# A change to a kernel

A Trainium2 kernel in raw Bass. Each change is traced through the code before it is run; then its result is given, and at the end why.

## The inputs

From the reference program:

~~~python
kernel_name = 'mk_vit_tower_cls_d2_tok_img768_r4_66144b'
~~~

The reference program's inputs, by name, type and shape:

~~~text
x: float32 [32, 3, 64, 64]
cls_tok: float32 [1, 1, 192]
L0_tok_W: float32 [192, 768]
L0_tok_b: float32 [192]
L0_attn_w_qkv: float32 [192, 576]
L0_attn_b_qkv: float32 [576]
L0_attn_w_l: float32 [12, 12]
L0_attn_b_l: float32 [12]
L0_attn_w_w: float32 [12, 12]
L0_attn_b_w: float32 [12]
L0_attn_w_proj: float32 [192, 192]
L0_attn_b_proj: float32 [192]
L0_ffn_norm_scale: float32 [192]
L0_ffn_gate_w: float32 [16, 192]
L0_ffn_gate_b: float32 [16]
L0_ffn_mlp1_w: float32 [16, 768, 192]
L0_ffn_mlp1_b: float32 [16, 768]
L0_ffn_mlp2_w: float32 [16, 192, 384]
L0_ffn_mlp2_b: float32 [16, 192]
L1_attn_Wb: float32 [192, 192]
L1_attn_bb: float32 [192]
L1_attn_Wd: float32 [192, 1]
L1_attn_bd: float32 [1]
L1_attn_Wi: float32 [192, 192]
L1_attn_bi: float32 [192]
L1_attn_gamma: float32 [192]
L1_attn_beta: float32 [192]
L1_ffn_router_w: float32 [192, 8]
L1_ffn_wi: float32 [8, 192, 768]
L1_ffn_wo: float32 [8, 768, 192]
~~~

## The kernel

This version passes the check below. Parts that the changes do not touch are left out, as marked.

~~~python
from contextlib import ExitStack
import concourse.bass as bass
from concourse import mybir
F32 = mybir.dt.float32
F32R = mybir.dt.float32r
ALU = mybir.AluOpType
ACT = mybir.ActivationFunctionType
AX_X = mybir.AxisListType.X
IMAGES, PATCHES, DIM = 32, 16, 192
SEQ = PATCHES + 1
TOKENS = IMAGES * SEQ
IMG_TILE = 7
TILE = IMG_TILE * SEQ
NTILES = -(-IMAGES // IMG_TILE)
TILE_IMGS = [min(IMG_TILE, IMAGES - IMG_TILE * i) for i in range(NTILES)]
ROWS = [n * SEQ for n in TILE_IMGS]
HALF = TOKENS // 2
KA, KB = 128, DIM - 128
PIX = 768
PIXC = PIX // 128
HEADS, HDIM = 12, 16
HG = HEADS // 2
HROWS = HG * SEQ
HD = HG * HDIM
# ... lines 25 to 29 left out
NBLK = DIM // 3
LIMIT = 7.0
EPS = 1e-5
# ... lines 33 to 36 left out
def layout(blocks):
    at, out = 0, {}
# ... lines 39 to 45 left out
PK2, PK2_COLS = layout([
    ("scale", DIM), ("gate_a", E0), ("gate_b", E0), ("gb", E0), ("b1", E0 * 6),
    ("wall_a", 7 * NBLK), ("wall_b", 7 * NBLK), ("ball", 7), ("gamma", DIM), ("beta", DIM),
    ("sel", NBLK), ("rout_a", E1), ("rout_b", E1)])
RW, RW_COLS = layout([
    ("ones", 128), ("bv", DIM), ("bw", HEADS * SEQ), ("b2", DIM)])
def build(nc, xp, tokw, rows, pk1, pk2, w0, w1, out):
    ctx = ExitStack()
    with ctx:
        def sb(name, shape, dt=F32, stack=ctx):
            return stack.enter_context(nc.sbuf_tensor(name, shape, dt))
        def sem(name):
            return ctx.enter_context(nc.semaphore(name))
        pk2_sb = sb("pk2_sb", [128, PK2_COLS])
        rows_sb = sb("rows_sb", [16, RW_COLS])
        ident = sb("ident", [128, 128])
        h = sb("h", [128, NTILES, DIM])
        xn = sb("xn", [128, NTILES, DIM])
        xw = sb("xw", [128, NTILES, DIM])
        xt = sb("xt", [128, 2, TOKENS])
        stats = sb("stats", [128, NTILES, 6])
# ... lines 67 to 73 stand in the diff
        grec = sb("grec", [128, NTILES])
        gexp = sb("gexp", [128, NTILES, E0])
        top8 = sb("top8", [128, NTILES, 8])
        above = sb("above", [128, NTILES, E0])
# ... lines 78 to 83 left out
        eps_col, half_pi_col = eps_t[:, 0:1], hpi_t[:, 0:1]
# ... lines 85 to 95 left out
        pk1_sb = sb("pk1_sb", [128, PK1_COLS], stack=early)
# ... lines 97 to 108 left out
        wmix = sb("wmix", [128, 2, HG * 2, SEQ], stack=early)
# ... lines 110 to 113 left out
        bvec = sb("bvec", [128, 3, HALF], stack=scan)
# ... lines 115 to 121 left out
        dec = sb("dec", [128, HALF], stack=scan)
# ... lines 123 to 129 left out
        rmat = sb("rmat", [128, SEQ, 3, 4, IMAGES // 2], stack=scan)
# ... lines 131 to 142 left out
        ps = ctx.enter_context(nc.psum_tensor("ps", [128, 8, 512], F32))
# ... lines 144 to 146 left out
        def p2(name, r=128):
            a, n = PK2[name]
            return pk2_sb[0:r, a:a + n]
# ... lines 150 to 154 left out
        tokw_in, rows_in, pk1_in, pk2_in, ident_in = (sem(n) for n in ("tokw_in", "rows_in", "pk1_in", "pk2_in", "ident_in"))
        xp_in = [sem(f"xp_in{i}") for i in range(NTILES)]
        cleared = sem("cleared")
        tok_mm, h0_ready = sem("tok_mm"), sem("h0_ready")
        ln = [dict(step=sem(f"ln{k}_step"), mean=sem(f"ln{k}_mean"), sd=sem(f"ln{k}_sd"),
                   xn=sem(f"ln{k}_xn")) for k in range(5)]
        tr = [dict(mm=sem(f"tr{k}_mm"), act=sem(f"tr{k}_act"), dve=sem(f"tr{k}_dve")) for k in range(5)]
        qk_mm, q_ready, k_ready, v_mm, v_ready = (sem(n) for n in ("qk_mm", "q_ready", "k_ready", "v_mm", "v_ready"))
# ... lines 163 to 166 left out
        wmix_ready, mix_mm, abd_ready, proj_mm, h1_ready = (
            sem(n) for n in ("wmix_ready", "mix_mm", "abd_ready", "proj_mm", "h1_ready"))
        ssq_ready, rms_sd, rms_rs, t_ready = (sem(n) for n in ("ssq_ready", "rms_sd", "rms_rs", "t_ready"))
# ... lines 170 to 174 left out
        b1_ready, hx_ready, hb_ready, bw_in = (sem(n) for n in ("b1_ready", "hx_ready", "hb_ready", "bw_in"))
# ... lines 176 to 180 left out
        wall_mm, bvec_ready, dec_ready, inj_ready = (sem(n) for n in ("wall_mm", "bvec_ready", "dec_ready", "inj_ready"))
        nsq_ready, norm_ready, ang_ready, sin_ready, rot_step, wq_ready = (
            sem(n) for n in ("nsq_ready", "norm_ready", "ang_ready", "sin_ready", "rot_step", "wq_ready"))
        scan_step = [sem(f"scan_step{k}") for k in range(2)]
        base2_ready, hz_act, hz_dve, ht_mm, ht_ready, h3_ready = (
            sem(n) for n in ("base2_ready", "hz_act", "hz_dve", "ht_mm", "ht_ready", "h3_ready"))
        stored = sem("stored")
# ... lines 188 to 193 stand in the diff
            dict(E=E1, C=C1, W2=W2C1, dram=w1, s=moe[1]),
        ]
        def periods(eng, n_experts, period):
            period(0, 0, 0, 0, True, True)
# ... lines 198 to 204 left out
        block = ctx.enter_context(nc.Block())
        @block.sync
        def _(sp):
            sp.dma_start(tokw_sb[:], tokw.rearrange("p (c d) -> p c d", d=DIM)).then_inc(tokw_in, 16)
# ... lines 209 to 216 stand in the diff
            def load2(layer, dram, e, k):
                n = layer["W2"]
                sp.dma_start(raw2[k][:, 0:n], dram[bass.ds(e, 1), :, 2 * W1C:2 * W1C + n].rearrange("a p c -> (a p) c"))\
                  .then_inc(layer["s"]["raw2"][k], 16)
            for n, layer in enumerate(LAYERS):
                s = layer["s"]
                for k in range(2):
                    if n:
                        sp.wait_ge(LAYERS[0]["s"]["w1_hi"], 2 * (E0 - 1 + k))
                        sp.wait_ge(LAYERS[0]["s"]["w1_lo"], 2 * (E0 - 1 + k))
                    load1(layer, layer["dram"], k, k)
                    if n:
                        sp.wait_ge(LAYERS[0]["s"]["w2_hi"], E0 - 1 + k)
                        sp.wait_ge(LAYERS[0]["s"]["w2_lo"], E0 - 1 + k)
                    load2(layer, layer["dram"], k, k)
                with sp.Fori(0, layer["E"] // 2 - 1) as i:
                    for k in range(2):
                        sp.wait_ge(s["w1_hi"], 4 * i + 2 * k + 2)
                        sp.wait_ge(s["w1_lo"], 4 * i + 2 * k + 2)
                        load1(layer, layer["dram"], 2 * i + 2 + k, k)
                        sp.wait_ge(s["w2_hi"], 2 * i + k + 1)
                        sp.wait_ge(s["w2_lo"], 2 * i + k + 1)
                        load2(layer, layer["dram"], 2 * i + 2 + k, k)
            for i in range(NTILES):
                sp.wait_ge(moe[1]["y"], NTILES * (E1 - 1) + i + 1)
                sp.dma_start(out[tile_cols(i), :], h[0:ROWS[i], i, :]).then_inc(stored, 16)
            sp.wait_ge(stored, 16 * NTILES)
# ... lines 244 to 256 stand in the diff
                act.activation(xt[:, 0, 0:4 * TILE].rearrange("p (t c) -> p t c", t=4),
                               ps[:, b0, :].rearrange("p (t c) -> p t c", t=4)[:, :, 0:TILE], ACT.Copy)\
                   .then_inc(tr[k]["act"], 1)
                act.activation(xt[:, 0, 4 * TILE:TOKENS], ps[:, b0 + 2, 0:ROWS[4]], ACT.Copy).then_inc(tr[k]["act"], 1)
                act.activation(xt[0:n, 1, 4 * TILE:TOKENS], ps[0:n, b0 + 2, 128:128 + ROWS[4]], ACT.Copy)\
                   .then_inc(tr[k]["act"], 1)
            def split_x(k, t):
                act.wait_ge(tr[t]["act"], 3)
                act.wait_ge(tr[t]["dve"], 1)
                act.activation(xa_hi[:], xt[:, 0, :], ACT.Copy).then_inc(xhi[k], 1)
                act.activation(xb_hi[:], xt[:, 1, :], ACT.Copy).then_inc(xhi[k], 1)
                act.activation(xb_hl[0:64, :], xt[0:64, 1, :], ACT.Copy).then_inc(xhi[k], 1)
            def split_w1(layer, e, k, pair, reused):
                s = layer["s"]
                act.wait_ge(s["raw1"][k], 16 * pair + 16)
                if reused:
                    act.wait_ge(s["up"], 6 * e - 6)
                for a in (0, W1C):
                    act.activation(w1_hi[k][:, a:a + W1C], raw1[k][:, a:a + W1C], ACT.Copy).then_inc(s["w1_hi"], 1)
# ... lines 276 to 283 left out
            act.wait_ge(pk1_in, 16)
            for c in range(2):
                act.wait_ge(qk_mm, 2 * c + 2)
                act.activation(k_sb[0:HD, c, :].rearrange("p (a b) -> p a b", a=2), ps[0:HD, 4 * c + 2:4 * c + 4, 0:HALF],
                               ACT.Identity, bias=p1("bqk")[0:HD, 2 + c:3 + c]).then_inc(k_ready, 1)
# ... lines 289 to 296 left out
            def mixed_out(n):
                act.wait_ge(lg_mm, n + 1)
                at = QUARTERS[n]
                act.activation(lg[0:HROWS, at, :], ps[0:HROWS, 4 + at, 0:HALF], ACT.Identity,
                               bias=p1("bl")[0:HROWS, at // 2:at // 2 + 1]).then_inc(lg_ready, 1)
            def exp_scores(n):
                act.wait_ge(lg_shift, n + 1)
                act.activation(prob[0:HROWS, QUARTERS[n], :], lg[0:HROWS, QUARTERS[n], :], ACT.Exp).then_inc(exp_ready, 1)
# ... lines 305 to 312 left out
            mixed_out(2)
            mixed_out(3)
            exp_scores(2)
            exp_scores(3)
# ... lines 317 to 325 stand in the diff
                act.wait_ge(rt[k]["shift"], 1)
                act.activation(gexp[:, :, 0:E], gexp[:, :, 0:E], ACT.Exp).then_inc(rt[k]["exp"], 1)
            def period0(p, k, pair, age, has_up, has_next):
                layer, s = LAYERS[0], moe[0]
                def linear(j):
# ... lines 331 to 334 left out
                    act.activation(lin[:, j, :].rearrange("p (a b) -> p a b", a=2), ps[:, slot:slot + 2, 0:HALF],
                                   ACT.Identity, bias=b1x[:, bass.ds(6 * p + 3 + j, 1)]).then_inc(s["lin"], 1)
# ... lines 337 to 355 left out
                if has_next:
                    split_w1(layer, p + 2, k, pair + 1, True)
                if not has_up:
# ... lines 359 to 361 left out
                    act.activation(comb_t[:, 4, 0:ROWS[4]], ps[0:E0, 4, 0:ROWS[4]], ACT.Copy).then_inc(ct_ready, 1)
                if has_up:
                    split_w2(layer, p, k, pair, age > 1)
                    high(2, p, k)
            exps(0, E0)
# ... lines 367 to 391 stand in the diff
            for c in range(3):
                act.activation(hz[0:64, c, 0:HALF].rearrange(halves, t=SEQ),
                               hs[0:64, :, c, :].rearrange("p t b -> p b t"), ACT.Copy).then_inc(hz_act, 1)
            for i, r in enumerate(ROWS):
                act.wait_ge(ht_mm, i + 1)
                act.activation(xw[0:r, i, :].rearrange("p (b c) -> p c b", c=3),
                               ps[0:r, i, 0:DIM].rearrange("p (c b) -> p c b", c=3), ACT.Copy).then_inc(ht_ready, 1)
            root(3)
            root(4)
            evac_transposed(4, 5, 128)
            split_x(1, 4)
            def period1(p, k, pair, age, has_up, has_next):
                layer, s = LAYERS[1], moe[1]
# ... lines 405 to 413 left out
                if has_next:
                    split_w1(layer, p + 2, k, pair + 1, True)
# ... lines 416 to 418 left out
        @block.gpsimd
        def _(pool):
            pool.memset(eps_t[:], EPS).then_inc(cleared, 1)
# ... lines 422 to 428 stand in the diff
                s = layer["s"]
                if reused:
                    pool.wait_ge(s["up"], 6 * e - 6)
                for n, a in enumerate((0, W1C)):
                    pool.wait_ge(s["w1_hi"], 2 * e + n + 1)
                    pool.tensor_tensor(w1_lo[k][:, a:a + W1C], raw1[k][:, a:a + W1C], w1_hi[k][:, a:a + W1C].bitcast(F32),
                                       ALU.subtract).then_inc(s["w1_lo"], 1)
            def low_w2(layer, e, k, pair, reused):
# ... lines 437 to 440 left out
                pool.tensor_tensor(w2_lo[k][:, 0:n], raw2[k][:, 0:n], w2_hi[k][:, 0:n].bitcast(F32), ALU.subtract)\
                    .then_inc(s["w2_lo"], 1)
            def make_period(layer):
                def period(p, k, pair, age, has_up, has_next):
                    if has_next:
                        low_w1(layer, p + 2, k, pair + 1, True)
# ... lines 447 to 449 left out
            pool.wait_ge(pk1_in, 16)
            pool.wait_ge(ln[0]["xn"], NTILES)
            for i, r in enumerate(ROWS):
                pool.tensor_tensor(h[0:r, i, :], h[0:r, i, :], p1("bp", r), ALU.add).then_inc(hb_ready, 1)
            low_w1(LAYERS[0], 0, 0, 0, False)
            low_w1(LAYERS[0], 1, 1, 0, False)
            pool.wait_ge(ln[1]["xn"], NTILES)
# ... lines 457 to 464 stand in the diff
            for i, r in enumerate(ROWS):
                pool.tensor_tensor(h[0:r, i, :], h[0:r, i, :], xn[0:r, i, :], ALU.add).then_inc(hx_ready, 1)
                pool.wait_ge(hx_ready, NTILES + 2 + i)
                pool.tensor_tensor(h[0:r, i, :], h[0:r, i, :], p2("beta", r), ALU.add).then_inc(base2_ready, 1)
            pool.wait_ge(rot_step, DQ_STEP)
# ... lines 470 to 475 stand in the diff
            def row_stats(k, src, ready):
                s = ln[k]
                for i, r in enumerate(ROWS):
                    ready(i)
                    dve.bn_stats(stats[0:r, i, :], src[0:r, i, :]).then_inc(s["step"], 1)
                for i, r in enumerate(ROWS):
                    dve.wait_ge(s["step"], i + 1)
                    dve.bn_aggr(mv[0:r, i, :], stats[0:r, i, :]).then_inc(s["mean"], 1)
            def layer_norm(k, src, ready):
                s = ln[k]
                row_stats(k, src, ready)
# ... lines 487 to 496 stand in the diff
            def evac_transposed(k, b0, n=KB):
                dve.wait_ge(tr[k]["mm"], NTILES)
                dve.tensor_copy(xt[0:n, 1, 0:4 * TILE].rearrange("p (t c) -> p t c", t=4),
                                ps[0:n, b0 + 1, :].rearrange("p (t c) -> p t c", t=4)[:, :, 0:TILE]).then_inc(tr[k]["dve"], 1)
            def split_x(k):
                dve.wait_ge(xhi[k], 1)
                dve.tensor_tensor(xa_lo[:], xt[:, 0, :], xa_hi[:].bitcast(F32), ALU.subtract).then_inc(xlo[k], 1)
                dve.wait_ge(xhi[k], 2)
                dve.tensor_tensor(xb_hl[64:128, :], xt[64:128, 1, :], xb_hi[64:128, :].bitcast(F32), ALU.subtract)\
                   .then_inc(xlo[k], 1)
            def router(k, E, top, on_probs):
                s, n = rt[k], [0]
                def step(ins):
                    n[0] += 1
                    ins.then_inc(s["step"], 1)
# ... lines 512 to 521 left out
                def logits():
                    dve.wait_ge(s["mm"], NTILES)
                    bank = ps[:, 6, 0:NTILES * E].rearrange("p (t e) -> p t e", e=E)
                    for tiles, m in ((slice(0, 4), TILE), (slice(4, 5), ROWS[4])):
                        n[0] += 1
                        if k == 0:
                            dve.tensor_tensor(gl[0:m, tiles, 0:E], bank[0:m, tiles, :], p2("gb", m).unsqueeze(1)
                                              .to_broadcast([m, tiles.stop - tiles.start, E]), ALU.add).then_inc(s["step"], 1)
                        else:
                            dve.tensor_copy(gl[0:m, tiles, 0:E], bank[0:m, tiles, :]).then_inc(s["step"], 1)
                    dve.wait_ge(s["step"], n[0])
                    step(dve.tensor_reduce(gmax[:], g, AX_X, ALU.max))
                    dve.tensor_tensor(x, g, each(gmax[:]), ALU.subtract).then_inc(s["shift"], 1)
# ... lines 535 to 548 left out
                def places(d0, d1):
                    d = d0
                    while d < d1:
# ... lines 552 to 555 left out
                        step(dve.tensor_tensor(b[:, :, d:E], a[:, :, d:E], a[:, :, 0:E - d], ALU.add))
                        d *= 2
                def weights():
                    place = same[(E.bit_length() - 1) % 2][:, :, 0:E]
                    step(dve.tensor_tensor(place, place, each(count[:]), ALU.add))
                    step(dve.scalar_tensor_tensor(place, place, float(top), equal[:, :, 0:E], ALU.is_le, ALU.mult))
                    step(dve.tensor_tensor(place, place, above[:, :, 0:E], ALU.add))
                    if not on_probs:
                        dve.wait_ge(s["exp"], 1)
                    last = dve.tensor_tensor(c, place, x, ALU.mult)
                    if not on_probs:
                        step(last)
                        normalize(c)
                        last = dve.tensor_tensor(c, c, each(grec[:]), ALU.mult)
# ... lines 570 to 580 stand in the diff
                dve.wait_ge(qk_mm, 2 * c + 1)
                dve.tensor_scalar(q_sb[0:HD, c, :].rearrange("p (a b) -> p a b", a=2), ps[0:HD, 4 * c:4 * c + 2, 0:HALF],
                                  p1("bqk")[0:HD, c:c + 1], HDIM ** -0.5, ALU.add, ALU.mult).then_inc(q_ready, 1)
            for c in range(2):
                dve.wait_ge(q_ready, c + 1)
                for g in range(HG):
                    dve.tensor_scalar(qd[0:HD, c, :, g * SEQ:(g + 1) * SEQ], q_sb[0:HD, c, :].rearrange("p (b n) -> p b n", n=SEQ),
                                      p1("head")[0:HD, g:g + 1], None, ALU.mult).then_inc(qd_ready, 1)
            delta = p1("delta", HROWS).unsqueeze(1).to_broadcast([HROWS, 2 * HEADS, SEQ])
            for mix, name, ready in ((lmix, "wl", lmix_ready), (wmix, "ww", wmix_ready)):
                dve.tensor_tensor(mix[0:HROWS].rearrange("p a g n -> p (a g) n"),
                                  p1(name, HROWS).unsqueeze(2).to_broadcast([HROWS, 2 * HEADS, SEQ]), delta, ALU.mult)\
                   .then_inc(ready, 1)
            by_image = [HROWS, IMAGES // 2, SEQ]
            def shift(n):
                at = QUARTERS[n]
                x = lg[0:HROWS, at, :].rearrange("p (b m) -> p b m", m=SEQ)
                dve.wait_ge(lg_ready, n + 1)
                dve.tensor_reduce(smax[0:HROWS, at, :], x, AX_X, ALU.max).then_inc(smax_ready, 1)
# ... lines 600 to 602 left out
            def normalize_probs(n):
                at = QUARTERS[n]
                y = prob[0:HROWS, at, :].rearrange("p (b m) -> p b m", m=SEQ)
                dve.wait_ge(exp_ready, n + 1)
                dve.tensor_reduce(ssum[0:HROWS, at, :], y, AX_X, ALU.add).then_inc(ssum_ready, 1)
                dve.wait_ge(ssum_ready, n + 1)
                dve.reciprocal(srec[0:HROWS, at, :], ssum[0:HROWS, at, :]).then_inc(srec_ready, 1)
# ... lines 610 to 620 left out
            for i, r in enumerate(ROWS):
# ... lines 622 to 625 left out
                by = [r, HEADS, ni, SEQ]
                dve.tensor_tensor(abd[i % 2][0:r, :, 0:r].rearrange("p g (b n) -> p g b n", n=SEQ),
                                  ps[0:r, 4 + i % 2, 0:HEADS * SEQ].rearrange("p (g n) -> p g n", n=SEQ).unsqueeze(2)
                                  .to_broadcast(by),
# ... lines 630 to 647 stand in the diff
            dve.tensor_copy(b1v[:, :, 0:C0], p2b[:, :, 0:C0]).then_inc(b1_ready, 1)
            dve.tensor_scalar(b1v[:, :, C0:6], p2b[:, :, C0:6], 1.0, None, ALU.add).then_inc(b1_ready, 1)
            evac_transposed(2, 0, 128)
            split_x(0)
            def add_expert(s, p, k, i, age):
                r = ROWS[i]
# ... lines 654 to 656 left out
                dve.scalar_tensor_tensor(h[0:r, i, :], ps[0:r, DOWN_BANKS[i], 0:DIM], comb[0:r, i, bass.ds(p - 1, 1)],
                                         h[0:r, i, :], ALU.mult, ALU.add).then_inc(s["y"], 1)
            def bias_rows():
                dve.wait_ge(moe[0]["y"], NTILES * (E0 - 1))
                for i, r in enumerate(ROWS):
                    dve.wait_ge(b2_mm, i + 1)
                    dve.tensor_tensor(h[0:r, i, :], ps[0:r, BIAS_BANKS[i], 0:DIM], h[0:r, i, :], ALU.add)\
# ... lines 664 to 666 left out
            def period0(p, k, pair, age, has_up, has_next):
                s = moe[0]
                def gate(j):
# ... lines 670 to 673 left out
                    dve.tensor_scalar(glu[:, j, :].rearrange("p (a b) -> p a b", a=2), ps[:, slot:slot + 2, 0:HALF],
                                      b1x[:, bass.ds(6 * p + j, 1)], LIMIT, ALU.add, ALU.min).then_inc(s["glu"], 1)
# ... lines 676 to 679 left out
                def value(j):
# ... lines 681 to 684 left out
                    dve.tensor_tensor(aval[:, j, :], gact[:, j, :], lin[:, j, :], ALU.mult).then_inc(s["aval"], 1)
# ... lines 686 to 691 left out
                def add(i):
# ... lines 693 to 720 left out
                add(2)
                if has_up:
                    value(2)
                add(3)
                add(4)
# ... lines 726 to 729 left out
            layer_norm(2, h, lambda i: dve.wait_ge(moe[0]["y"], NTILES * (E0 - 1) + i + 1))
            evac_transposed(3, 5)
            n = [0]
            def part(ins):
                n[0] += 1
                ins.then_inc(rot_step, 1)
            def step(ins):
# ... lines 737 to 743 stand in the diff
            dve.wait_ge(norm_ready, 1)
            step(dve.tensor_scalar(norm[:], norm[:], 1e-8, None, ALU.max))
            part(dve.tensor_scalar(turns[:], norm[:], 0.25 / PI, MAGIC, ALU.mult, ALU.add))
            step(dve.tensor_scalar(half_ang[:], norm[:], 0.5, None, ALU.mult))
            step(dve.tensor_scalar(turns[:], turns[:], MAGIC, None, ALU.subtract))
            step(dve.scalar_tensor_tensor(half_ang[:], turns[:], -TWO_PI_HI, half_ang[:], ALU.mult, ALU.add))
            step(dve.scalar_tensor_tensor(half_ang[:], turns[:], -TWO_PI_LO, half_ang[:], ALU.mult, ALU.add))
            dve.tensor_scalar(half_ang[:], half_ang[:], 3.1415925, -3.1415925, ALU.min, ALU.max).then_inc(ang_ready, 1)
            dve.wait_ge(ang_ready, 1)
            dve.scalar_tensor_tensor(habs[:], half_ang[:], -1.0, half_ang[:], ALU.mult, ALU.max).then_inc(ang_ready, 1)
            step(dve.reciprocal(rnorm[:], norm[:]))
            part(dve.tensor_tensor(bun[:, 0, :], bvec[:, 2, :], rnorm[:], ALU.mult))
# ... lines 756 to 762 stand in the diff
            step(dve.scalar_tensor_tensor(dq[:], qv[:], 2.0, d2, ALU.mult, ALU.mult))
            assert n[0] == DQ_STEP
            part(dve.tensor_tensor(qq[:], dq[:], qv[:], ALU.mult))
            part(dve.tensor_tensor(qx[:, 0:2, :], dq[:, 0:2, :], qv[:, 1:3, :], ALU.mult))
            part(dve.tensor_tensor(qx[:, 2, :], dq[:, 0, :], qv[:, 2, :], ALU.mult))
            dve.wait_ge(rot_step, DQ_STEP + 1)
            step(dve.tensor_tensor(bsq[:], d2, qq[:], ALU.subtract))
            def entry(o, c):
                return rmat[:, :, o, c, :].rearrange("p t b -> p b t")
            def by_image(ap):
                return ap.rearrange("p (b t) -> p b t", t=SEQ)
            for o, (a, b) in enumerate(((1, 2), (2, 0), (0, 1))):
                part(dve.tensor_tensor(entry(o, o), by_image(bsq[:, a, :]), by_image(qq[:, b, :]), ALU.subtract))
            dve.wait_ge(wq_ready, 1)
# ... lines 777 to 783 stand in the diff
                for chain in range(2):
                    im = slice(chain * QI, (chain + 1) * QI)
                    if t > 1:
                        dve.wait_ge(scan_step[chain], 2 * t - 2)
                    dve.tensor_tensor(prod[:, :, :, im], rmat[:, t, :, :, im], hs[:, t - 1, :, im].unsqueeze(1)
                                      .to_broadcast([128, 3, 4, QI]), ALU.mult).then_inc(scan_step[chain], 1)
                for chain in range(2):
                    im = slice(chain * QI, (chain + 1) * QI)
                    dve.wait_ge(scan_step[chain], 2 * t - 1)
                    dve.tensor_reduce(hs[:, t, 0:3, im], prod[:, :, :, im].rearrange("p o c b -> p o b c"), AX_X, ALU.add)\
                       .then_inc(scan_step[chain], 1)
            for chain in range(2):
                dve.wait_ge(scan_step[chain], 2 * SEQ - 2)
# ... lines 797 to 800 left out
            row_stats(3, xw, lambda i: dve.wait_ge(ht_ready, i + 1))
            for i, r in enumerate(ROWS):
                dve.wait_ge(ln[3]["mean"], i + 1)
                dve.scalar_tensor_tensor(xw[0:r, i, :], xw[0:r, i, :], mv[0:r, i, 0:1], p2("gamma", r), ALU.subtract,
                                         ALU.mult).then_inc(t_ready, 1)
            dve.wait_ge(ln[3]["sd"], 1)
            dve.reciprocal(rstd[:], sd[:]).then_inc(ln[3]["step"], 1)
            dve.wait_ge(ln[3]["step"], NTILES + 1)
# ... lines 809 to 813 left out
            layer_norm(4, h, lambda i: dve.wait_ge(h3_ready, i + 1))
# ... lines 815 to 817 left out
            def period1(p, k, pair, age, has_up, has_next):
                s = moe[1]
                for j in range(C1):
                    if has_up:
# ... lines 822 to 825 left out
                        dve.scalar_tensor_tensor(hid_lo[k][:, j, :].rearrange("p (a b) -> p a b", a=2),
                                                 ps[:, slot:slot + 2, 0:HALF], 0.0,
                                                 hid_hi[k][:, j, :].bitcast(F32).rearrange("p (a b) -> p a b", a=2),
                                                 ALU.max, ALU.subtract).then_inc(s["hid_lo"], 1)
# ... lines 830 to 845 left out
        def _(pe):
            def transposes(k, src, ready, b0, twice):
                for i, r in enumerate(ROWS):
# ... lines 849 to 852 left out
                    ins = pe.transpose(ps[0:KB, b, c:c + r], src[0:r, i, 128:DIM], ident[0:r, 0:r])
                    if twice:
                        ins = pe.matmul(ps[KB:128, b, c:c + r], src[0:r, i, 128:DIM], ident[0:r, 0:r], start=True,
                                        stop=True, skip_group_check=True)
                    ins.then_inc(tr[k]["mm"], 1)
# ... lines 858 to 860 left out
            def group(dst, pairs):
                for n, (a, b) in enumerate(pairs):
                    ins = pe.matmul(dst, a, b, start=(n == 0), stop=(n == len(pairs) - 1), skip_group_check=True)
                return ins
            pe.wait_ge(tokw_in, 16)
            for i, r in enumerate(ROWS):
                pe.wait_ge(xp_in[i], 16)
                a = PIXC * TILE * i
                group(ps[0:r, i, 0:DIM], [(xp_sb[:, a + c * r:a + (c + 1) * r], tokw_sb[:, c, :]) for c in range(PIXC)])\
                    .then_inc(tok_mm, 1)
            pe.wait_ge(ident_in, 16)
            transposes(0, xn, lambda i: pe.wait_ge(ln[0]["xn"], i + 1), 5, False)
            xt_ready(0)
            pe.wait_ge(pk1_in, 16)
            for n, (c, which) in enumerate(((0, 0), (0, 1), (1, 0), (1, 1))):
                w0_ = which * DIM + c * HD
                for kc, (name, kk) in enumerate((("wqkv_a", KA), ("wqkv_b", KB))):
                    for hh in range(2):
                        ins = pe.matmul(ps[0:HD, 2 * n + hh, 0:HALF], p1(name, kk)[:, w0_:w0_ + HD],
                                        xt[0:kk, kc, hh * HALF:(hh + 1) * HALF], start=(kc == 0), stop=(kc == 1),
                                        skip_group_check=True)
                ins.then_inc(qk_mm, 1)
            for i, r in enumerate(ROWS):
                pe.wait_ge(q_ready, (1, 1, 1, 1, 2)[i])
                pe.wait_ge(k_ready, (0, 0, 1, 1, 1)[i]) if i >= 2 else None
                group(ps[0:r, i, 0:DIM], [
                    (rw("ones")[:, 0:r], rw("bv")),
                    (xt[0:KA, 0, tile_cols(i)], p1("wqkv_a")[:, 2 * DIM:3 * DIM]),
                    (xt[0:KB, 1, tile_cols(i)], p1("wqkv_b", KB)[:, 2 * DIM:3 * DIM])]).then_inc(v_mm, 1)
            pe.wait_ge(v_ready, NTILES)
            pe.wait_ge(k_ready, 2)
            def scores(n):
                hf, ih = QUARTERS[n] // 2, QUARTERS[n] % 2
                pe.wait_ge(qd_ready, (hf + 1) * HG)
                for b in range(IMAGES // 2):
                    img = ih * (IMAGES // 2) + b
                    ins = pe.matmul(ps[0:HROWS, QUARTERS[n], b * SEQ:(b + 1) * SEQ], qd[0:HD, hf, img, :],
                                    k_sb[0:HD, hf, img * SEQ:(img + 1) * SEQ], start=True, stop=True, skip_group_check=True)
                ins.then_inc(sc_mm, 1)
            def mix_scores(n):
# ... lines 901 to 903 left out
                group(ps[0:HROWS, 4 + QUARTERS[n], 0:HALF], [
                    (lmix[0:HROWS, hf, gh * HG:(gh + 1) * HG].rearrange("p g n -> p (g n)"), sco[0:HROWS, 2 * hf + ih, :])
# ... lines 906 to 910 left out
            mix_scores(1)
            scores(3)
            mix_scores(2)
# ... lines 914 to 920 stand in the diff
                pe.wait_ge(prob_ready, 4)
                if i >= 2:
                    pe.wait_ge(abd_ready, i - 1)
                pairs = []
                for hf, K in ((0, HROWS + 1), (1, HROWS)):
                    both = prob[0:K, 2 * hf:2 * hf + 2, :].rearrange("p a b -> p (a b)")
                    pairs.append((both[:, tile_cols(i)], wmix[0:K, hf].rearrange("p g n -> p (g n)")))
                group(ps[0:r, 4 + i % 2, 0:HEADS * SEQ], pairs).then_inc(mix_mm, 1)
            def attend(i):
                r = ROWS[i]
                pe.wait_ge(abd_ready, i + 1)
                for q in range(HEADS // 2):
                    at = 32 * (q % 4)
                    b, c = (q // 4, 128 * i) if i < 4 else (2, 128 * (q // 4))
                    ins = group(ps[at:at + 32, b, c:c + r],
                                [(v_pad[0:r, i, g, :], abd[i % 2][0:r, g, 0:r]) for g in (2 * q, 2 * q + 1)])
                ins.then_inc(tr[1]["mm"], 1)
# ... lines 938 to 943 left out
            for i, r in enumerate(ROWS):
                group(ps[0:r, 3 + i, 0:DIM], [
                    (xt[0:KA, 0, tile_cols(i)], p1("wp_a")),
                    (xt[0:KB, 1, tile_cols(i)], p1("wp_b", KB))]).then_inc(proj_mm, 1)
            transposes(2, xw, lambda i: pe.wait_ge(t_ready, i + 1), 0, True)
            xt_ready(2)
            pe.wait_ge(pk2_in, 16)
            pe.wait_ge(h1_ready, NTILES)
            for i, r in enumerate(ROWS):
                group(ps[0:r, 6, i * E0:(i + 1) * E0], [
                    (xt[0:KA, 0, tile_cols(i)], p2("gate_a")),
                    (xt[0:KB, 1, tile_cols(i)], p2("gate_b", KB))]).then_inc(rt[0]["mm"], 1)
            def up(layer, p, k, age):
# ... lines 957 to 960 left out
                for j in range(6):
# ... lines 962 to 977 left out
                    for n, (w, x) in enumerate(parts):
                        for hh in range(2):
                            ins = pe.matmul(ps[:, slot + hh, 0:HALF], w, x[:, hh * HALF:(hh + 1) * HALF], start=(n == 0),
                                            stop=(n == len(parts) - 1), skip_group_check=True)
                    ins.then_inc(s["up"], 1)
            def down(layer, p, k, age, has_up):
# ... lines 984 to 987 left out
                for i, r in enumerate(ROWS):
# ... lines 989 to 1000 left out
                    group(ps[0:r, DOWN_BANKS[i], 0:DIM], pairs).then_inc(s["down"], 1)
# ... lines 1002 to 1015 left out
            def bias_rows():
# ... lines 1017 to 1019 left out
                for i, r in enumerate(ROWS):
# ... lines 1021 to 1023 left out
                for i, r in enumerate(ROWS):
                    if i >= 3:
                        pe.wait_ge(base_ready, i - 2)
                    pe.matmul(ps[0:r, BIAS_BANKS[i], 0:DIM], comb_t[:, i, 0:r], rw("b2", E0), start=True, stop=True)\
                      .then_inc(b2_mm, 1)
            x_split(0)
# ... lines 1030 to 1046 stand in the diff
                    at = ps[0:r, i, c * NBLK:(c + 1) * NBLK]
                    if b <= HALF:
                        ins = pe.transpose(at, hz[0:64, c, a:b], ident[0:64, 0:64])
                    elif a >= HALF:
                        ins = pe.transpose(at, hz[64:128, c, a:b], ident[64:128, 64:128])
                    else:
                        ins = pe.matmul(at, hz[:, c, a:b], p2("sel"), start=True, stop=True, skip_group_check=True)
                ins.then_inc(ht_mm, 1)
            transposes(4, xn, lambda i: pe.wait_ge(ln[4]["xn"], i + 1), 5, True)
            xt_ready(4)
            for i, r in enumerate(ROWS):
                group(ps[0:r, 6, i * E1:(i + 1) * E1], [
                    (xt[0:KA, 0, tile_cols(i)], p2("rout_a")),
                    (xt[0:KB, 1, tile_cols(i)], p2("rout_b", KB))]).then_inc(rt[1]["mm"], 1)
            x_split(1)
            periods(pe, E1, make_period(LAYERS[1], rt[1], lambda: None))
def lay_out(a):
# ... lines 1064 to 1072 left out
        for name, (at, width) in where.items():
# ... lines 1074 to 1084 left out
    tokb[0:TILE:SEQ] = a["cls_tok"].reshape(DIM)
    tokw = np.concatenate([tokw, tokb], axis=1)
    bqkv = a["L0_attn_b_qkv"]
    rows = pack(RW, RW_COLS, {
        "ones": np.ones((1, 128), np.float32), "bv": bqkv[None, 2 * DIM:],
        "bw": np.repeat(a["L0_attn_b_w"], SEQ)[None], "b2": a["L0_ffn_mlp2_b"]}, 16)
    wqkv_a, wqkv_b = ab(a["L0_attn_w_qkv"])
    wp_a, wp_b = ab(a["L0_attn_w_proj"])
    wl, ww = (np.repeat(a[name].reshape(2, HG, HEADS), SEQ, axis=1) for name in ("L0_attn_w_l", "L0_attn_w_w"))
    at = np.arange(HROWS)
    pk1 = pack(PK1, PK1_COLS, {
        "ident": np.eye(128, dtype=np.float32), "wqkv_a": wqkv_a, "wqkv_b": wqkv_b,
        "bqk": bqkv[0:2 * DIM].reshape(4, HD).T, "wl": np.concatenate([wl[0], wl[1]], axis=1),
        "head": (np.arange(HD)[:, None] // HDIM == np.arange(HG)).astype(np.float32),
        "bl": np.repeat(a["L0_attn_b_l"].reshape(2, HG), SEQ, axis=1).T, "ww": np.concatenate([ww[0], ww[1]], axis=1),
        "delta": (at[:, None] % SEQ == np.arange(SEQ)).astype(np.float32),
        "mask": (np.arange(TILE)[:, None] // SEQ == np.arange(IMG_TILE)).astype(np.float32),
# ... lines 1102 to 1109 stand in the diff
    rout_a, rout_b = ab(a["L1_ffn_router_w"])
    b1 = a["L0_ffn_mlp1_b"].reshape(E0, F0, 2).transpose(0, 2, 1).reshape(E0 * 6, 128).T
    pk2 = pack(PK2, PK2_COLS, {
        "scale": every_row(a["L0_ffn_norm_scale"]), "gamma": every_row(a["L1_attn_gamma"]), "beta": every_row(a["L1_attn_beta"]),
        "gate_a": gate_a, "gate_b": gate_b, "gb": np.broadcast_to(a["L0_ffn_gate_b"], (128, E0)), "b1": b1,
        "wall_a": wall_a, "wall_b": wall_b,
        "ball": np.concatenate([ball, ball]), "sel": np.concatenate([np.eye(NBLK, dtype=np.float32)] * 2),
        "rout_a": rout_a, "rout_b": rout_b})
    def expert_blocks(first, second):
        E, C = first.shape[0], second.shape[1] // 128
        tail = first[:, KA:DIM]
        second = second.reshape(E, C, 128, DIM).transpose(0, 2, 1, 3).reshape(E, 128, C * DIM)
        return np.concatenate([first[:, 0:KA], np.concatenate([tail, tail], axis=1), second], axis=2)
# ... lines 1123 to 1125 left out
    return {"xp": xp, "tokw": tokw, "rows": rows, "pk1": pk1, "pk2": pk2, "w0": w0, "w1": w1}
# ... lines 1127 to 1140 left out
~~~

## The check

Each version is built for the chip and then run in the instruction-level simulator with its race detector on. The run must end, and the outputs must be finite and agree with the reference within bounds. A version can fail by a data race, a semaphore race, a deadlock, NaN or inf, wrong values, a read of memory that it has not written, or a refusal by the build. The simulator fills memory that was never written with NaN and refuses most reads of bytes that still belong to an earlier tile.

## Change 1, to the kernel above

~~~diff
--- before.py
+++ after.py
@@ -67,7 +67,9 @@
         mv = sb("mv", [128, NTILES, 2])
         sd = sb("sd", [128, NTILES])
         rstd = sb("rstd", [128, NTILES])
-        ssq = sb("ssq", [128, NTILES])
+        squares = sb("squares", [128, 2, NTILES])
+        roots = sb("roots", [128, 2, NTILES])
+        rroots = sb("rroots", [128, 2, NTILES])
         gl = sb("gl", [128, NTILES, E0])
         gmax = sb("gmax", [128, NTILES])
         gsum = sb("gsum", [128, NTILES])
@@ -188,6 +190,7 @@
         DOWN_BANKS = (0, 1, 2, 6, 7)
         BIAS_BANKS = (5, 3, 4, 5, 3)
         QUARTERS = (0, 2, 1, 3)
+        CLEARED = 7
         DQ_STEP = 15
         LAYERS = [
             dict(E=E0, C=C0, W2=W2C0, dram=w0, s=moe[0]),
@@ -209,8 +212,11 @@
             for i in range(NTILES):
                 cols = slice(PIXC * TILE * i, PIXC * (TILE * i + ROWS[i]))
                 sp.dma_start(xp_sb[:, cols], xp[:, cols]).then_inc(xp_in[i], 16)
-                if i == 0:
-                    sp.dma_start(rows_sb[:], rows).then_inc(rows_in, 16)
+            sp.dma_start(pk1_sb[:], pk1).then_inc(pk1_in, 16)
+            sp.dma_start(rows_sb[:], rows).then_inc(rows_in, 16)
+            sp.dma_start(wmix[HROWS:HROWS + 1, 0].rearrange("p g n -> p (g n)"),
+                         rows[0:1, RW["bw"][0]:RW["bw"][0] + HEADS * SEQ]).then_inc(bw_in, 16)
+            sp.dma_start(pk2_sb[:], pk2).then_inc(pk2_in, 16)
             def load1(layer, dram, e, k):
                 sp.dma_start(raw1[k][:], dram[bass.ds(e, 1), :, 0:2 * W1C].rearrange("a p c -> (a p) c"))\
                   .then_inc(layer["s"]["raw1"][k], 16)
@@ -244,13 +250,9 @@
         @block.scalar
         def _(act):
             act.dma_start(ident[:], pk1[:, 0:128]).then_inc(ident_in, 16)
-            act.dma_start(pk1_sb[:], pk1).then_inc(pk1_in, 16)
-            act.dma_start(pk2_sb[:], pk2).then_inc(pk2_in, 16)
-            act.dma_start(wmix[HROWS:HROWS + 1, 0].rearrange("p g n -> p (g n)"),
-                          rows[0:1, RW["bw"][0]:RW["bw"][0] + HEADS * SEQ]).then_inc(bw_in, 16)
             def root(k):
                 act.wait_ge(ln[k]["mean"], NTILES)
-                act.wait_ge(cleared, 8)
+                act.wait_ge(cleared, CLEARED)
                 act.activation(sd[:], mv[:, :, 1], ACT.Sqrt, bias=eps_col).then_inc(ln[k]["sd"], 1)
             def evac_transposed(k, b0, n=KB):
                 act.wait_ge(tr[k]["mm"], NTILES)
@@ -317,9 +319,9 @@
             split_w1(LAYERS[0], 0, 0, 0, False)
             split_w1(LAYERS[0], 1, 1, 0, False)
             evac_transposed(1, 0)
-            root(1)
-            act.wait_ge(ssq_ready, 2)
-            act.activation(sd[:], ssq[:], ACT.Sqrt, bias=eps_col).then_inc(rms_sd, 1)
+            act.wait_ge(ssq_ready, 4)
+            act.wait_ge(cleared, CLEARED)
+            act.activation(roots[:], squares[:], ACT.Sqrt, bias=eps_col).then_inc(rms_sd, 1)
             evac_transposed(2, 0, 128)
             split_x(0, 2)
             def exps(k, E):
@@ -367,25 +369,32 @@
             periods(act, E0, period0)
             root(2)
             evac_transposed(3, 5)
-            split_w1(LAYERS[1], 0, 0, 0, False)
-            split_w1(LAYERS[1], 1, 1, 0, False)
-            halves = "p (b t) -> p b t"
+            def wall_out(func, dst, n, half):
+                bank, a = 2 * (n // 2) + half, 64 * (n % 2)
+                act.wait_ge(wall_mm, bank + 1)
+                return act.activation(dst, ps[a:a + 64, bank, 0:HALF], func, bias=p2("ball")[a:a + 64, n:n + 1])
             for c in range(3):
-                act.wait_ge(wall_mm, c + 1)
-                act.activation(bvec[:, c, :], ps[:, c, 0:HALF], ACT.Identity, bias=p2("ball")[:, c:c + 1])\
-                   .then_inc(bvec_ready, 1)
-            act.wait_ge(wall_mm, 4)
-            act.activation(dec[:], ps[:, 6, 0:HALF], ACT.Sigmoid, bias=p2("ball")[:, 6:7]).then_inc(dec_ready, 1)
+                wall_out(ACT.Identity, bvec[0:64, c, :], c, 0).then_inc(bvec_ready, 1)
             act.wait_ge(nsq_ready, 1)
             act.activation(norm[:], norm[:], ACT.Sqrt).then_inc(norm_ready, 1)
-            for c in range(3):
-                act.wait_ge(wall_mm, 5 + c)
-                act.activation(rmat[:, :, c, 3, :].rearrange("p t b -> p b t"),
-                               ps[:, 3 + c, 0:HALF].rearrange(halves, t=SEQ), ACT.Identity,
-                               bias=p2("ball")[:, 3 + c:4 + c]).then_inc(inj_ready, 1)
+            for half in range(2):
+                wall_out(ACT.Sigmoid, dec[64 * half:64 * half + 64, :], 3, half).then_inc(dec_ready, 1)
             act.wait_ge(ang_ready, 2)
             act.activation(sin_h[:], half_ang[:], ACT.Sin).then_inc(sin_ready, 1)
             act.activation(cos_h[:], habs[:], ACT.Sin, scale=-1.0, bias=half_pi_col).then_inc(sin_ready, 1)
+            halves = "p (b t) -> p b t"
+            for half in range(2):
+                for c in range(2):
+                    bank, a, o = 4 + half, 64 * c, 64 * half
+                    act.wait_ge(wall_mm, bank + 1)
+                    act.activation(rmat[o:o + 64, :, c, 3, :].rearrange("p t b -> p b t"),
+                                   ps[a:a + 64, bank, 0:HALF].rearrange(halves, t=SEQ), ACT.Identity,
+                                   bias=p2("ball")[a:a + 64, 4 + c:5 + c]).then_inc(inj_ready, 1)
+            act.wait_ge(wall_mm, 8)
+            act.activation(rmat[:, :, 2, 3, :].rearrange("p t b -> p b t"), ps[:, 6, 0:HALF].rearrange(halves, t=SEQ),
+                           ACT.Identity, bias=p2("ball")[:, 6:7]).then_inc(inj_ready, 1)
+            split_w1(LAYERS[1], 0, 0, 0, False)
+            split_w1(LAYERS[1], 1, 1, 0, False)
             for chain in range(2):
                 act.wait_ge(scan_step[chain], 2 * SEQ - 2)
             act.wait_ge(hx_ready, NTILES + 1)
@@ -422,7 +431,6 @@
             pool.memset(hpi_t[:], PI / 2).then_inc(cleared, 1)
             pool.memset(h[:], 0.0).then_inc(cleared, 1)
             pool.memset(mv[:], 1.0).then_inc(cleared, 1)
-            pool.memset(ssq[:], 1.0).then_inc(cleared, 1)
             pool.memset(gl[:], 0.0).then_inc(cleared, 1)
             pool.memset(v_pad[:], 0.0).then_inc(cleared, 1)
             def low_w1(layer, e, k, pair, reused):
@@ -457,8 +465,6 @@
             for i, r in enumerate(ROWS):
                 pool.tensor_tensor(h[0:r, i, :], h[0:r, i, :], xn[0:r, i, :], ALU.add).then_inc(hx_ready, 1)
             periods(pool, E0, make_period(LAYERS[0]))
-            low_w1(LAYERS[1], 0, 0, 0, False)
-            low_w1(LAYERS[1], 1, 1, 0, False)
             pool.wait_ge(tr[3]["mm"], NTILES)
             pool.memset(hz[:], 0.0).then_inc(hx_ready, 1)
             pool.wait_ge(ln[2]["xn"], NTILES)
@@ -470,6 +476,8 @@
             pool.wait_ge(sin_ready, 2)
             pool.tensor_tensor(wq[:], dq[:], cos_h[:].unsqueeze(1).to_broadcast([128, 3, HALF]), ALU.mult)\
                 .then_inc(wq_ready, 1)
+            low_w1(LAYERS[1], 0, 0, 0, False)
+            low_w1(LAYERS[1], 1, 1, 0, False)
             periods(pool, E1, make_period(LAYERS[1]))
         @block.vector
         def _(dve):
@@ -487,10 +495,6 @@
                 dve.wait_ge(s["sd"], 1)
                 dve.reciprocal(rstd[:], sd[:]).then_inc(s["step"], 1)
                 dve.wait_ge(s["step"], NTILES + 1)
-                if k == 1:
-                    dve.tensor_tensor(ssq[:], mv[:, :, 1], rstd[:], ALU.mult).then_inc(ssq_ready, 1)
-                    dve.wait_ge(ssq_ready, 1)
-                    dve.tensor_tensor(ssq[:], ssq[:], rstd[:], ALU.mult).then_inc(ssq_ready, 1)
                 for i, r in enumerate(ROWS):
                     dve.tensor_scalar(xn[0:r, i, :], src[0:r, i, :], mv[0:r, i, 0:1], rstd[0:r, i:i + 1], ALU.subtract,
                                       ALU.mult).then_inc(s["xn"], 1)
@@ -570,11 +574,13 @@
                     last.then_inc(s["comb"], 1)
                 return logits, probs, largest, places, weights
             dve.memset(prob[96:128], 1.0).then_inc(cleared, 1)
-            dve.wait_ge(cleared, 8)
-            for i, r in enumerate(ROWS):
+            dve.wait_ge(cleared, CLEARED)
+            def embedded(i):
+                r = ROWS[i]
                 dve.wait_ge(tok_mm, i + 1)
                 dve.tensor_tensor(h[0:r, i, :], ps[0:r, i, 0:DIM], tokw_sb[0:r, PIXC, :], ALU.add).then_inc(h0_ready, 1)
-            layer_norm(0, h, lambda i: dve.wait_ge(h0_ready, i + 1))
+                dve.wait_ge(h0_ready, i + 1)
+            layer_norm(0, h, embedded)
             evac_transposed(0, 5)
             dve.wait_ge(pk1_in, 16)
             for c in range(2):
@@ -630,18 +636,31 @@
                                   p1("mask", r)[:, 0:ni].unsqueeze(1).unsqueeze(3).to_broadcast(by), ALU.mult)\
                    .then_inc(abd_ready, 1)
             evac_transposed(1, 0)
-            for i, r in enumerate(ROWS):
+            def attended(i):
+                r = ROWS[i]
                 dve.wait_ge(proj_mm, i + 1)
                 dve.wait_ge(hb_ready, i + 1)
                 dve.tensor_tensor(h[0:r, i, :], ps[0:r, 3 + i, 0:DIM], h[0:r, i, :], ALU.add).then_inc(h1_ready, 1)
-            layer_norm(1, h, lambda i: dve.wait_ge(h1_ready, i + 1))
+                dve.wait_ge(h1_ready, i + 1)
+            row_stats(1, h, attended)
+            dve.wait_ge(ln[1]["mean"], NTILES)
+            dve.tensor_copy(squares[:, 0, :], mv[:, :, 1]).then_inc(ssq_ready, 1)
+            dve.tensor_scalar(squares[:, 1, :], mv[:, :, 1], EPS, None, ALU.add).then_inc(ssq_ready, 1)
+            dve.wait_ge(ssq_ready, 2)
+            dve.reciprocal(squares[:, 1, :], squares[:, 1, :]).then_inc(ssq_ready, 1)
+            dve.wait_ge(ssq_ready, 3)
+            dve.tensor_tensor(squares[:, 1, :], squares[:, 1, :], mv[:, :, 1], ALU.mult).then_inc(ssq_ready, 1)
             dve.wait_ge(rms_sd, 1)
-            dve.wait_ge(ln[1]["xn"], NTILES)
-            dve.reciprocal(rstd[:], sd[:]).then_inc(rms_rs, 1)
+            dve.reciprocal(rroots[:], roots[:]).then_inc(rms_rs, 1)
             dve.wait_ge(rms_rs, 1)
+            for i, r in enumerate(ROWS):
+                dve.tensor_scalar(xn[0:r, i, :], h[0:r, i, :], mv[0:r, i, 0:1], rroots[0:r, 0, i:i + 1], ALU.subtract,
+                                  ALU.mult).then_inc(ln[1]["xn"], 1)
             dve.wait_ge(pk2_in, 16)
             for i, r in enumerate(ROWS):
-                dve.scalar_tensor_tensor(xw[0:r, i, :], xn[0:r, i, :], rstd[0:r, i:i + 1], p2("scale", r), ALU.mult, ALU.mult)\
+                dve.wait_ge(ln[1]["xn"], i + 1)
+                dve.scalar_tensor_tensor(xw[0:r, i, :], xn[0:r, i, :], rroots[0:r, 1, i:i + 1], p2("scale", r), ALU.mult,
+                                         ALU.mult)\
                    .then_inc(t_ready, 1)
             b1v = b1x[:].rearrange("p (e j) -> p e j", j=6)
             p2b = p2("b1").rearrange("p (e j) -> p e j", j=6)
@@ -737,7 +756,12 @@
                 part(ins)
                 dve.wait_ge(rot_step, n[0])
             part(dve.memset(hs[:, :, 3, :], 1.0))
-            dve.wait_ge(bvec_ready, 3)
+            for c in range(3):
+                bank, a = 2 * (c // 2) + 1, 64 * (c % 2)
+                dve.wait_ge(wall_mm, bank + 1)
+                dve.tensor_scalar(bvec[64:128, c, :], ps[a:a + 64, bank, 0:HALF], p2("ball")[a:a + 64, c:c + 1], None,
+                                  ALU.add).then_inc(bvec_ready, 1)
+            dve.wait_ge(bvec_ready, 6)
             step(dve.tensor_tensor(bsq[:], bvec[:], bvec[:], ALU.mult))
             step(dve.tensor_tensor(norm[:], bsq[:, 0, :], bsq[:, 1, :], ALU.add))
             dve.tensor_tensor(norm[:], norm[:], bsq[:, 2, :], ALU.add).then_inc(nsq_ready, 1)
@@ -756,7 +780,7 @@
             part(dve.scalar_tensor_tensor(bun[:, 1, :], bvec[:, 1, :], -1.0, rnorm[:], ALU.mult, ALU.mult))
             step(dve.tensor_tensor(bun[:, 2, :], bvec[:, 0, :], rnorm[:], ALU.mult))
             by = [128, 3, HALF]
-            dve.wait_ge(dec_ready, 1)
+            dve.wait_ge(dec_ready, 2)
             d2 = dec[:].unsqueeze(1).to_broadcast(by)
             dve.wait_ge(sin_ready, 1)
             step(dve.tensor_tensor(qv[:], bun[:], sin_h[:].unsqueeze(1).to_broadcast(by), ALU.mult))
@@ -777,7 +801,7 @@
             for o, c, pair, w, op in ((0, 1, 0, 2, ALU.subtract), (0, 2, 2, 1, ALU.add), (1, 0, 0, 2, ALU.add),
                                       (1, 2, 1, 0, ALU.subtract), (2, 0, 2, 1, ALU.subtract), (2, 1, 1, 0, ALU.add)):
                 part(dve.tensor_tensor(entry(o, c), by_image(qx[:, pair, :]), by_image(wq[:, w, :]), op))
-            dve.wait_ge(inj_ready, 3)
+            dve.wait_ge(inj_ready, 5)
             step(dve.tensor_copy(hs[:, 0, 0:3, :], rmat[:, 0, :, 3, :]))
             QI = IMAGES // 4
             for t in range(1, SEQ):
@@ -914,7 +938,7 @@
             mix_scores(3)
             pe.wait_ge(wmix_ready, 1)
             pe.wait_ge(bw_in, 16)
-            pe.wait_ge(cleared, 8)
+            pe.wait_ge(cleared, CLEARED)
             pe.wait_ge(v_ready, NTILES)
             def mix(i):
                 r = ROWS[i]
@@ -1030,17 +1054,16 @@
             periods(pe, E0, make_period(LAYERS[0], rt[0], bias_rows))
             transposes(3, xn, lambda i: pe.wait_ge(ln[2]["xn"], i + 1), 5, False)
             xt_ready(3)
-            for n in (0, 1, 2, 6, 3, 4, 5):
-                for kc, (name, kk) in enumerate((("wall_a", KA), ("wall_b", KB))):
-                    for hh in range(2):
-                        ins = pe.matmul(ps[hh * 64:(hh + 1) * 64, n, 0:HALF], p2(name, kk)[:, n * NBLK:(n + 1) * NBLK],
-                                        xt[0:kk, kc, hh * HALF:(hh + 1) * HALF], start=(kc == 0), stop=(kc == 1),
-                                        skip_group_check=True)
-                ins.then_inc(wall_mm, 1)
+            for n in range(4):
+                for hh in range(2):
+                    w = slice(2 * n * NBLK, min(2 * n + 2, 7) * NBLK)
+                    at = ps[0:128, 2 * n + hh, 0:HALF] if n < 3 else ps[hh * 64:(hh + 1) * 64, 6, 0:HALF]
+                    group(at, [(p2(name, kk)[:, w], xt[0:kk, kc, hh * HALF:(hh + 1) * HALF])
+                               for kc, (name, kk) in enumerate((("wall_a", KA), ("wall_b", KB)))]).then_inc(wall_mm, 1)
             pe.wait_ge(hz_act, 3)
             pe.wait_ge(hz_dve, 3)
             pe.wait_ge(hx_ready, NTILES + 1)
-            pe.wait_ge(inj_ready, 3)
+            pe.wait_ge(inj_ready, 5)
             for i, r in enumerate(ROWS):
                 a, b = tile_cols(i).start, tile_cols(i).stop
                 for c in range(3):
@@ -1102,8 +1125,8 @@
         "wp_a": wp_a, "wp_b": wp_b, "bp": every_row(a["L0_attn_b_proj"])})
     def comps(w):
         return w.reshape(-1, NBLK, 3).transpose(0, 2, 1).reshape(-1, DIM)
-    wall = np.concatenate([comps(a["L1_attn_Wb"]), comps(a["L1_attn_Wi"]), np.repeat(a["L1_attn_Wd"], NBLK, axis=1)], axis=1)
-    ball = np.concatenate([comps(a["L1_attn_bb"]), comps(a["L1_attn_bi"]), np.repeat(a["L1_attn_bd"], NBLK)[None]], axis=1)
+    wall = np.concatenate([comps(a["L1_attn_Wb"]), np.repeat(a["L1_attn_Wd"], NBLK, axis=1), comps(a["L1_attn_Wi"])], axis=1)
+    ball = np.concatenate([comps(a["L1_attn_bb"]), np.repeat(a["L1_attn_bd"], NBLK)[None], comps(a["L1_attn_bi"])], axis=1)
     ball = ball.reshape(7, NBLK).T
     wall_a, wall_b = ab(wall)
     gate_a, gate_b = ab(a["L0_ffn_gate_w"].T)
~~~

### Trace

1. The hunks in order.
- Tiles: `ssq` goes; `squares`, `roots`, `rroots` of [128, 2, 5] arrive.
- `CLEARED = 7`.
- SP queue: `rows` leaves its place after `xp` tile 0. `pk1`, `rows`, the `wmix` row and `pk2` follow all five `xp` loads; the ACT queue keeps only `ident`.
- ACT: `root(1)` goes and one root serves both halves. Wall evacuation is split by half, and `split_w1` for layer 1 moves later.
- Pool: one memset fewer; `low_w1` for layer 1 moves after `wq`.
- DVE: `embedded` and `attended` merge loops; norm 1 is rewritten; `bvec[64:128]` comes from DVE; `dec_ready` 2, `inj_ready` 5.
- PE: `CLEARED`; wall matmuls pair two blocks over banks 0 to 6; `inj_ready` 5.
- Host: the `wall` and `ball` order becomes b, d, i.

2. `CLEARED`. Pool increments for `eps_t`, `hpi_t`, `h`, `mv`, `gl` and `v_pad`, six in all. DVE's `prob[96:128]` memset makes seven. The three waits on 7 therefore need every clear.

3. Norm 1 values. `mv` is memset to 1.0 over all rows, so full-partition reads are defined. `squares[:,0]` is var and `squares[:,1]` is var/(var+EPS). The root with `eps_col` gives sqrt(var+EPS) and sqrt(var/(var+EPS)+EPS). The old code reached the second value through `rstd` squared, so the mathematics agrees.

4. Norm 1 order. DVE waits `mean` 5, then increments `ssq_ready` 1 and 2, waits 2, writes to 3, waits 3, writes to 4. ACT waits 4. `rms_sd` guards `roots` and `rms_rs` guards `rroots`. Each `xw` multiply waits `ln[1]["xn"]` i+1. The removed `root(1)` took its waits on `mean` and `cleared` with it; DVE's `mean` wait and ACT's new `CLEARED` wait replace them. Pool reads `xn` only after count 5. All are DVE or ACT operations on SBUF, starting at partition 0.

5. Merged loops. `embedded(0)` waits `tok_mm` 1, adds, waits `h0_ready` 1, then `bn_stats` reads tile 0; tile 4 waits 5. `attended(i)` also needs `hb_ready` i+1, which Pool gives after `ln[0]["xn"]` 5, already past. No cycle appears.

6. Wall banks. n=0 writes bank 0 then 1 and n=2 writes 4 then 5, with 128 columns each. n=3 writes bank 6 rows 0-63, then 64-127. The counts run 1 to 8. Component n sits in bank 2*(n//2)+half at rows 64*(n%2). For dec (n=3) that is bank 2+half, rows 64-127. Injection 4+c is in bank 4+half at 64*c, and the last is in bank 6 after 8. `ball` is held twice over the partitions, so `[a:a+64]` has its values, and the host order matches. Starts at 0 and 64 are quadrant starts.

7. Could ACT and DVE meet in one bank and quadrant? For `bvec`, DVE reads bank 1 twice and bank 3 rows 0-63; ACT reads banks 0 and 2. ACT's dec reads of bank 2 and of bank 3 rows 64-127 follow `nsq_ready`, which follows DVE's reads. PE's new matmuls for reading count bank+1 are in later banks. The Trainium skill places collisions per bank and quadrant, so none is left.

8. Counts. `bvec_ready` is 3 from ACT plus 3 from DVE, awaited at 6. `dec_ready` is 2. `inj_ready` is 4+1 = 5, awaited by DVE and PE. `rot_step` gains nothing, so `DQ_STEP` 15 stands. ACT's chain needs DVE's `nsq_ready` and `ang_ready`, and DVE needs neither the moved splits nor `low_w1`. Pool gives `wq_ready` before `low_w1`. No deadlock is found.

9. Loads. Who waits for `rows_in`? The V product reads `rw("ones")` and `rw("bv")`. Ahead of it PE waits `tokw_in`, `xp_in[0..4]`, `ident_in`, `ln[0]["xn"]`, `xt_ready(0)`, `pk1_in` and `q_ready` 1. No `rows_in` wait is printed anywhere. Numbering from 861 `def group` to 900 `def mix_scores` leaves no unshown line there.

10. Could another engine carry it? DVE before `q_ready` waits `cleared`, `tok_mm`, `h0_ready`, `ln[0]["step"]`, `sd`, `tr[0]["mm"]`, `pk1_in` and `qk_mm`. ACT's printed waits name no `rows_in`. The unshown lines 276-283, 849-852 and 858-860 are just large enough for the definitions and calls they must hold (`split_w2`, `root(0)`, `evac_transposed(0, ...)`, the first transpose, `xt_ready`), though their text is not visible.

11. What ordered the old read? `rows` was issued on SP between `xp` tiles 0 and 1. PE waited `xp_in[1]` to `xp_in[4]`, later transfers of the same queue. If the checker grants queue order, those waits covered `rows`. The Trainium skill (DMA page) states that completion is not FIFO per issuing engine, so the chip gave no such promise. That the old version is clean fits a checker that grants it.

12. The new order is `xp` 0 to 4, `pk1`, `rows`, `wmix` row, `pk2`, raw weights. Every load awaited before V is `tokw`, `xp`, `pk1` or `ident`. The first three are issued before `rows`, and `ident` is on another queue. `bw_in` is awaited only after `mix_scores(3)`, and `raw1` is consumed on ACT after the attention scores. So even with queue order granted, nothing orders the write of `rows_sb` before PE's V tile 0 reads it.

13. The `wmix` row is still guarded by `bw_in`, and `pk1` and `pk2` by their own waits. Its row 102 is apart from DVE's rows 0-101.

14. Weighing: arithmetic, counts, banks and layouts close. The open place is `rows_sb`: written by the SP load, read by PE's V matmul, with the accidental cover removed. Its timing may give right data, yet the accesses are unordered. The forecast is a data race at the first V product, with the remaining doubt resting on a `rows_in` wait in the few unshown lines.

Verdict before the run: it fails with a data race (chance of passing: 35 in 100).

### Result

The version failed with a data race.

~~~text
RaceCondition: Single-core race (core 0)
READ(rows_sb) without proper synchronization with prior op WRITE(rows_sb) that updates rows_in to 16, but this READ only waited on rows_in >= 0. The prior op is SDMA packets on HWDGE queue of SP (qSPDynamicHW) engines 0,1,2,3,4,5,6,7,8,9,10,11,12,13,14,15 (#7 on engine 0).
Prior Instruction I-59 :  SP DMACopy out=[dt.float32@rows_sb_set:[[716, 16], [1, 716]]] in=[dt.float32@in_rows_set:[[716, 16], [1, 716]]] queue=qSPDynamicHW mode=Copy oob_is_err=True cce_op=AluOpType.bypass single_packet=False ant_dge_precooked=True  update:S[rows_in]+=16
Current Instruction I-2435 :  PE Matmult wait:S[q_ready]>=1 out=[dt.float32@ps_set:[[4096, 119], [1, 192]]] in=[dt.float32@rows_sb_set+128:[[716, 1], [1, 192]], dt.float32@rows_sb_set:[[716, 1], [1, 119]]] start_tensor_calc=True stop_tensor_calc=False tile_size=(32, 128) tile_position=(0, 0) 
~~~

## Trying a fix

Steps 9 to 12 found this fault: the message pairs SP's `rows` load (I-59, `rows_in` to 16) with PE's V product (I-2435), which waited on `rows_in` >= 0. A repair must supply a PE wait for 16 before the V loop.

~~~diff
--- before.py
+++ after.py
@@ -905,4 +905,5 @@
                                         skip_group_check=True)
                 ins.then_inc(qk_mm, 1)
+            pe.wait_ge(rows_in, 16)
             for i, r in enumerate(ROWS):
                 pe.wait_ge(q_ready, (1, 1, 1, 1, 2)[i])
~~~

The wait orders the whole `rows` load before the first V product, and the later `rw("b2", E0)` products follow on the same engine. The load is issued on SP before any printed SP wait, so no cycle arises. The count 16 comes from one load. The risk left is a second fault behind the first, in the rewritten norm or the split wall evacuation, where the recount of steps 3 to 8 closes. Chance of passing: 82 in 100.

The patched version passed the check.

The run confirms that `pe.wait_ge(rows_in, 16)` removes the reported race and that no second fault shows in the simulator; the patched version was not run on a chip. It cures the fault and takes back no part of the change. PE gives up only a V product begun before `rows` lands. "A repair must supply a PE wait" is too strong: a wait by DVE ahead of its first `q_ready` increment would order the read too.

## Why change 1 failed

The deciding rule is the one on the DMA page of the Trainium skill: only the full 16 on a DMA's own semaphore means by itself that its data has landed. A chip is therefore exposed too: V may read stale bias or ones.

Before the change, PE's waits on `xp_in[1]` to `xp_in[4]` likely protected the read. Those loads came after `rows`, and each engine's increment lands only after that engine's earlier writes. This covers `rows` where the later load uses all the engines of `rows`.

The trace in hindsight. The forecast was right. Steps 9 and 12 decided it, and they hold. One detail is false: step 2 speaks of three waits on 7, but the changed code has four (ACT's `root`, ACT's wait before `roots`, DVE's and PE's). All four use `CLEARED`, so its conclusion stands.

Step 10 rested on left-out lines, guessed to be "just large enough" for what they must hold; the message's `rows_in >= 0` settles that none of them supplies the wait.

Step 11 goes too far with "the chip gave no such promise". Completion is not FIFO in general, but a later load of the same queue that runs on all 16 engines covers an earlier one through its ordered increments. Its guess at why the checker accepted the old order is likely, not stated by the message.

The closed steps on banks, counts and the norm are borne out by the checker only, as the patched version keeps those lines.

To carry over. When a DMA load is moved along its queue, look for a wait on that load's own semaphore at 16 that is ordered before each read, whichever engine makes it; if there is none, find which later load's wait covered it and whether that cover survives the move.
